# DLRM embedding lookup, pairwise dot products and three-layer top MLP

A Trainium2 kernel in raw Bass, and a series of changes to it. Each change is traced through the code, then its result is given.

The kernel handles 2048 samples as 8 blocks of two 128-sample tiles, with one program per engine ordered by semaphores. The Pool queue gathers 19 table rows per sample by indirect DMA, while seven other tables are looked up by one-hot matmuls on the tensor engine; the scalar engine copies the turned features into `feat`. The tensor engine forms each sample's gram matrix, the vector engine copies it to `gram`, and the Sync queue stores it to a DRAM scratch and loads it back into `pairs` with the pair index on partitions. `dense` then runs three layers for the previous block, and the scalar engine applies bias and ReLU on the way out of PSUM. The last block's pairs and dense layers are split by tile, as runs 7 and 8, with `pairs_last` viewing the two halves of the bytes of `pairs`.

## The inputs

The reference program's inputs, by name, type and shape:

~~~text
r_bottom_output: float32 [2048, 128]
ids: int32 [2048, 26]
tbl_0: float32 [1000, 128]
tbl_1: float32 [1250, 128]
tbl_2: float32 [1250, 128]
tbl_3: float32 [1250, 128]
tbl_4: float32 [1250, 128]
tbl_5: float32 [1000, 128]
tbl_6: float32 [1250, 128]
tbl_7: float32 [1000, 128]
tbl_8: float32 [1250, 128]
tbl_9: float32 [125000, 128]
tbl_10: float32 [12500, 128]
tbl_11: float32 [1000, 128]
tbl_12: float32 [1250, 128]
tbl_13: float32 [1000, 128]
tbl_14: float32 [1000, 128]
tbl_15: float32 [1000, 128]
tbl_16: float32 [12500, 128]
tbl_17: float32 [1250, 128]
tbl_18: float32 [1000, 128]
tbl_19: float32 [12500, 128]
tbl_20: float32 [1250, 128]
tbl_21: float32 [12500, 128]
tbl_22: float32 [1250, 128]
tbl_23: float32 [1000, 128]
tbl_24: float32 [12500, 128]
tbl_25: float32 [1000, 128]
W_top1: float32 [479, 512]
b_top1: float32 [512]
W_top2: float32 [512, 256]
b_top2: float32 [256]
W_top3: float32 [256, 1]
~~~

## The kernel

This version passes the check below.

~~~python
from contextlib import ExitStack
import numpy as np
import concourse.bass as bass
from concourse import mybir
F32 = mybir.dt.float32
F16 = mybir.dt.float16
F32R = mybir.dt.float32r
I32 = mybir.dt.int32
ALU = mybir.AluOpType
ACT = mybir.ActivationFunctionType
P = 128
BATCH = 2048
D = 128
NTAB = 26
NF = NTAB + 1
FP = 32
TILES = BATCH // P
TB = 2
BLOCKS = TILES // TB
NB = TB * P
S = 4
Q = P // S
QB = TB * Q
UQ = 16
UNITS = Q // UQ
K = (NF - 1) // 2
FC = 9
PC = FC * K
NC = NF // FC
GW = NF + K
H1, H2 = 512, 256
V = 1000
VP = 125
VC = V // VP
SPLIT = 2
PICKED = [0, 5, 7, 11, 13, 14, 15]
X = len(PICKED)
TABLE_AT = [f for f in range(NTAB) if f not in PICKED] + PICKED
R = NF - X
ORDER = [0] + [f + 1 for f in TABLE_AT]
def cut(start, sizes, end):
    out = []
    for n in sizes:
        out.append(range(start, start + n))
        start += n
    assert start == end
    return out
ROWS = cut(0, [4, 4, 4, 4, 3, 1], R)
PICKS = cut(R, [2, 2, 2, 1], NF)
NR, NP = len(ROWS), len(PICKS)
HOT = 2
assert NP % HOT == 0
STEPS = [("gram", 1, 0), ("rows", 0, 0), ("gram", 1, 1), ("pick", 0), ("rows", 0, 1), ("pick", 1),
         ("rows", 0, 2), ("pick", 2), ("rows", 0, 3), ("pick", 3), ("rows", 0, 4), ("rows", 0, 5),
         ("dense", 1), ("gram", 0, 0), ("rows", 1, 0), ("gram", 0, 1), ("rows", 1, 1),
         ("rows", 1, 2), ("dense", 2), ("rows", 1, 3), ("rows", 1, 4), ("rows", 1, 5), ("dense", 3)]
GROUP_AT = {step: n for n, step in enumerate(s for s in STEPS if s[0] in ("pick", "rows"))}
GROUPS = len(GROUP_AT)
RING = 4
assert GROUPS % RING == 0
FEAT_START = [min(GROUP_AT["rows", t, 0], GROUP_AT["pick", 0]) for t in range(TB)]
FEAT_END = [max(GROUP_AT["rows", t, NR - 1], GROUP_AT["pick", NP - 1]) + 1 for t in range(TB)]
ROWS_END = [GROUP_AT["rows", t, NR - 1] + 1 for t in range(TB)]
MLP = 7
RUNS = BLOCKS + 1
SP_SAMPLES, POOL_SAMPLES = range(0, 3), range(3, S)
def pair_rows():
    rows = []
    for f in range(NF):
        for k in range(1, K + 1):
            a, b = sorted((ORDER[f], ORDER[(f + k) % NF]))
            rows.append(a * NF - a * (a + 1) // 2 + b - a - 1)
    return rows
def wait(eng, sem, value):
    if isinstance(value, int) and value <= 0:
        return
    eng.wait_ge(sem, value)
def tower(nc, bottom, idx_rows, idx_cols, tables, w1p, w1b, b1, w2, b2, w3, consts, out):
    with ExitStack() as ctx:
        def sb(name, shape, dt=F32):
            return ctx.enter_context(nc.sbuf_tensor(name, shape, dt))
        def sem(name):
            return ctx.enter_context(nc.semaphore(name))
        const = sb("const", [P, P + VC])
        ident = const[:, 0:P]
        w1p_sb = sb("w1p_sb", [PC, NC, H1])
        w1b_sb = sb("w1b_sb", [P, H1])
        w2_sb = sb("w2_sb", [P, H1 // P, H2])
        w3_sb = sb("w3_sb", [P, H2 // P])
        b1_sb = sb("b1_sb", [P, H1 // P])
        b2_sb = sb("b2_sb", [P, H2 // P])
        parts = sb("parts", [VP, X, SPLIT, VC, D], F32R)
        raw = [sb(f"raw{n}", [VP, VC, D]) for n in range(2)]
        idx = [sb(f"idx{t}", [P, R - 1], I32) for t in range(TB)]
        rows = [sb(f"rows{t}", [P, R, D]) for t in range(TB)]
        feat = [sb(f"feat{t}", [P, Q, S, FP]) for t in range(TB)]
        ids32 = sb("ids32", [P, X * NB], I32)
        ids16 = sb("ids16", [P, X * NB], F16)
        onehot = [sb(f"onehot{h}", [VP, VC, 2 * NB], F32R) for h in range(HOT)]
        gram = sb("gram", [P, NF, QB])
        gram_last = gram[:, :, :].rearrange("p g q -> p (g q)").rearrange("p (t g q) -> p t g q", t=TB, g=NF)
        pairs = sb("pairs", [PC, NC, S, QB])
        pairs_last = pairs[:, :, :, :].rearrange("p c s q -> p (c s q)")\
            .rearrange("p (t c s q) -> p t c s q", t=TB, c=NC, s=S)
        botT = sb("botT", [P, S, TB, Q])
        h1 = sb("h1", [P, H1 // P, NB])
        h2 = sb("h2", [P, H2 // P, NB])
        y = sb("y", [1, BLOCKS, NB])
        scratch = nc.dram_tensor("scratch", (BLOCKS - 1, P, GW, QB), F32, kind="Internal").ap()
        scratch_last = nc.dram_tensor("scratch_last", (TB, P, GW, Q), F32, kind="Internal").ap()
        turn_ps = ctx.enter_context(nc.psum_tensor("turn_ps", [P, RING, 4, P], F32))
        gram_ps = ctx.enter_context(nc.psum_tensor("gram_ps", [P, 2, 512], F32))
        mlp_ps = ctx.enter_context(nc.psum_tensor("mlp_ps", [P, 2, 2, NB], F32))
        const_in = sem("const_in")
        weights_in = sem("weights_in")
        raw_in = [sem(f"raw_in{n}") for n in range(2)]
        split = sem("split")
        part_lo = sem("part_lo")
        pad_zero = sem("pad_zero")
        idx_in = [sem(f"idx_in{t}") for t in range(TB)]
        bottom_in = [sem(f"bottom_in{t}") for t in range(TB)]
        ids_in = sem("ids_in")
        gathered = [[sem(f"gathered{t}_{k}") for k in range(NR)] for t in range(TB)]
        tile_open = sem("tile_open")
        group_done = sem("group_done")
        group_out = sem("group_out")
        ids_fp16 = sem("ids_fp16")
        onehot_done = sem("onehot_done")
        unit_done = sem("unit_done")
        unit_out = sem("unit_out")
        gram_stored = sem("gram_stored")
        pairs_in = [sem(f"pairs_in{c}") for c in range(NC)]
        last_pairs_in = [sem(f"last_pairs_in{c}") for c in range(NC)]
        last_pairs_pool = [sem(f"last_pairs_pool{c}") for c in range(NC)]
        bot_done = sem("bot_done")
        mlp_done = sem("mlp_done")
        mlp_out = sem("mlp_out")
        y_stored = sem("y_stored")
        block = ctx.enter_context(nc.Block())
        def pair_rows_of(scratch_of, c, s):
            flat = scratch_of[s * FP:(s + 1) * FP, :, :].rearrange("f g q -> (f g) q")
            at = FC * c * (GW + 1) + 1
            return flat[at:at + FC * (GW + 1), :].rearrange("(f g) n -> f g n", g=GW + 1)[:, 0:K, :]
        @block.sync
        def _(sp):
            def load_ids(b):
                wait(sp, ids_fp16, b)
                sp.dma_start(ids32[:, :], idx_cols[b].to_broadcast((P, X * NB))).then_inc(ids_in, 16)
            def load_tile(b, t):
                T = TB * b + t
                wait(sp, group_done, GROUPS * (b - 1) + ROWS_END[t])
                sp.dma_start(idx[t][:, :], idx_rows[T]).then_inc(idx_in[t], 16)
                sp.dma_start(rows[t][:, 0, :], bottom[T]).then_inc(bottom_in[t], 16)
            def store_gram(units, gram_of, scratch_of):
                sp.wait_ge(unit_out, units)
                sp.dma_start(scratch_of[:, 0:NF, :], gram_of).then_inc(gram_stored, 16)
                sp.dma_start(scratch_of[:, NF:GW, :], gram_of[:, 0:K, :]).then_inc(gram_stored, 16)
            def load_pairs(run, pairs_of, scratch_of, samples, loaded):
                sp.wait_ge(gram_stored, 2 * 16 * (run + 1))
                sp.wait_ge(bot_done, min(run, BLOCKS - 1) + 1 if isinstance(run, int) else run + 1)
                for c in range(NC):
                    for s in samples:
                        sp.dma_start(pairs_of(c, s), pair_rows_of(scratch_of, c, s)).then_inc(loaded[c], 16)
            def store_block(b):
                store_gram(TB * UNITS * (b + 1), gram[:, :, :], scratch[b])
            def load_block(b):
                load_pairs(b, lambda c, s: pairs[:, c, s, :], scratch[b], range(S), pairs_in)
            def store_y(blocks, samples, runs):
                sp.wait_ge(mlp_out, MLP * runs)
                sp.dma_start(out[:, blocks, samples], y[:, blocks, samples]).then_inc(y_stored, 16)
            def load_raw(n):
                wait(sp, part_lo, n - 1)
                sp.dma_start(raw[n % 2][:, :, :], tables[PICKED[n]].rearrange("(c p) d -> p c d", p=VP))\
                    .then_inc(raw_in[n % 2], 16)
            load_tile(0, 0)
            load_ids(0)
            sp.dma_start(const[:, :], consts).then_inc(const_in, 16)
            load_raw(0)
            load_raw(1)
            load_tile(0, 1)
            for n in range(2, X):
                load_raw(n)
            for dst, src in ((w1p_sb, w1p), (w1b_sb, w1b), (w2_sb, w2), (w3_sb, w3), (b1_sb, b1), (b2_sb, b2)):
                sp.dma_start(dst[:], src).then_inc(weights_in, 16)
            load_ids(1)
            load_tile(1, 0)
            with sp.Fori(1, BLOCKS - 1) as i:
                load_tile(i, 1)
                store_block(i - 1)
                load_ids(i + 1)
                load_block(i - 1)
                load_tile(i + 1, 0)
            load_tile(BLOCKS - 1, 1)
            store_block(BLOCKS - 2)
            load_block(BLOCKS - 2)
            for t in range(TB):
                store_gram(TB * UNITS * (BLOCKS - 1) + UNITS * (t + 1), gram_last[:, t, :, :], scratch_last[t])
                load_pairs(BLOCKS - 1 + t, lambda c, s: pairs_last[:, t, c, s, :], scratch_last[t],
                           *((range(S), pairs_in) if t == 0 else (SP_SAMPLES, last_pairs_in)))
            store_y(slice(0, BLOCKS - 1), slice(0, NB), BLOCKS - 1)
            store_y(slice(BLOCKS - 1, BLOCKS), slice(0, P), BLOCKS)
            store_y(slice(BLOCKS - 1, BLOCKS), slice(P, NB), RUNS)
            sp.wait_ge(y_stored, 16 * 3)
        @block.gpsimd
        def _(pool):
            def gather_tile(b, t):
                pool.wait_ge(idx_in[t], 16 * (b + 1))
                wait(pool, group_done, GROUPS * (b - 1) + ROWS_END[t])
                pool.sem_inc(tile_open, 1)
                for k, group in enumerate(ROWS):
                    for j in group:
                        if j == 0:
                            continue
                        pool.indirect_dma_start(
                            rows[t][:, j, :], None, tables[TABLE_AT[j - 1]],
                            bass.IndirectOffsetOnAxis(ap=idx[t][:, j - 1:j], axis=0)).then_inc(gathered[t][k], 16)
            for t in range(TB):
                gather_tile(0, t)
            with pool.Fori(1, BLOCKS) as i:
                for t in range(TB):
                    gather_tile(i, t)
            pool.wait_ge(gram_stored, 2 * 16 * RUNS)
            pool.wait_ge(bot_done, BLOCKS)
            for c in range(NC):
                for s in POOL_SAMPLES:
                    pool.dma_start(pairs_last[:, TB - 1, c, s, :], pair_rows_of(scratch_last[TB - 1], c, s))\
                        .then_inc(last_pairs_pool[c], 16)
        @block.tensor
        def _(pe):
            def group_slot(b, n):
                wait(pe, group_out, GROUPS * b + n - RING + 1)
            def turn_rows(b, t, k):
                n = GROUP_AT["rows", t, k]
                group_slot(b, n)
                if k == 0:
                    pe.wait_ge(bottom_in[t], 16 * (b + 1))
                loads = len([j for j in ROWS[k] if j])
                pe.wait_ge(gathered[t][k], 16 * loads * (b + 1))
                for a, j in enumerate(ROWS[k]):
                    last = pe.transpose(turn_ps[:, n % RING, a, :], rows[t][:, j, :], ident)
                last.then_inc(group_done, 1)
            def pick_rows(b, g):
                n = GROUP_AT["pick", g]
                group_slot(b, n)
                pe.wait_ge(onehot_done, NP * b + g + 1)
                for a, j in enumerate(PICKS[g]):
                    x = j - R
                    if isinstance(b, int) and b == 0:
                        pe.wait_ge(part_lo, x + 1)
                    for c in range(VC):
                        for m in range(SPLIT):
                            last = pe.matmul(turn_ps[:, n % RING, 2 * a:2 * a + 2, :], parts[:, x, m, c, :],
                                             onehot[g % HOT][:, c, a * NB:(a + 1) * NB],
                                             start=(c == 0 and m == 0), stop=(c == VC - 1 and m == SPLIT - 1))
                last.then_inc(group_done, 1)
            def gram_unit(b, t, u):
                T = TB * b + t
                if u == 0:
                    pe.wait_ge(group_out, GROUPS * b + FEAT_END[t])
                wait(pe, unit_out, UNITS * T + u - 1)
                for r in range(UQ):
                    for s in range(S):
                        last = pe.matmul(gram_ps[s * FP:(s + 1) * FP, u % 2, r * NF:(r + 1) * NF],
                                         feat[t][:, u * UQ + r, s, :], feat[t][:, u * UQ + r, s, 0:NF],
                                         start=(r == 0), stop=True, skip_group_check=True)
                last.then_inc(unit_done, 1)
            def dense(run, layer, t=None):
                n = NB if t is None else P
                if layer == 1:
                    pe.wait_ge(bot_done, run + 1)
                    if t is not None:
                        pe.wait_ge(mlp_out, MLP * run)
                    if isinstance(run, int) and run == 0:
                        pe.wait_ge(weights_in, 16 * 6)
                    bot = botT[:, :, :, :].rearrange("d s t q -> d (s t q)") if t is None else botT[:, :, t, :]
                    for j in range(4):
                        pe.matmul(mlp_ps[:, j // 2, j % 2, 0:n], w1b_sb[:, j * P:(j + 1) * P], bot,
                                  start=(j % 2 == 0), stop=False, skip_group_check=True)
                    for c in range(NC):
                        if t == TB - 1:
                            pe.wait_ge(last_pairs_in[c], 16 * len(SP_SAMPLES))
                            pe.wait_ge(last_pairs_pool[c], 16 * len(POOL_SAMPLES))
                        else:
                            pe.wait_ge(pairs_in[c], 16 * S * (run + 1))
                        chunk = pairs[:, c, :, :] if t is None else pairs_last[:, t, c, :, :]
                        for j in range(4):
                            last = pe.matmul(mlp_ps[:, j // 2, j % 2, 0:n], w1p_sb[:, c, j * P:(j + 1) * P],
                                             chunk.rearrange("p s q -> p (s q)"),
                                             start=False, stop=(c == NC - 1), skip_group_check=True)
                            if c == NC - 1:
                                last.then_inc(mlp_done, 1)
                elif layer == 2:
                    for j in range(2):
                        for c in range(4):
                            if j == 0:
                                pe.wait_ge(mlp_out, MLP * run + max(2, c + 1))
                            last = pe.matmul(mlp_ps[:, j, 0, 0:n], w2_sb[:, c, j * P:(j + 1) * P], h1[:, c, 0:n],
                                             start=(c == 0), stop=(c == 3))
                        last.then_inc(mlp_done, 1)
                else:
                    for c in range(2):
                        pe.wait_ge(mlp_out, MLP * run + 5 + c)
                        last = pe.matmul(mlp_ps[0:1, 0, 0, 0:n], w3_sb[:, c:c + 1], h2[:, c, 0:n],
                                         start=(c == 0), stop=(c == 1))
                    last.then_inc(mlp_done, 1)
            def first_block():
                for kind, *step in STEPS:
                    if kind == "pick":
                        pick_rows(0, *step)
                    elif kind == "rows":
                        turn_rows(0, *step)
                    elif kind == "gram" and step[0] == 0:
                        gram_unit(0, *step)
            def block_steps(b, steps):
                for kind, *step in steps:
                    if kind == "pick":
                        pick_rows(b, *step)
                    elif kind == "rows":
                        turn_rows(b, *step)
                    elif kind == "gram":
                        gram_unit(b - step[0], *step)
                    elif kind == "dense":
                        dense(b - 1, *step)
            pe.wait_ge(const_in, 16)
            pe.wait_ge(pad_zero, TB)
            first_block()
            with pe.Fori(1, BLOCKS - 1) as i:
                block_steps(i, STEPS)
            block_steps(BLOCKS - 1, STEPS)
            for u in range(UNITS):
                gram_unit(BLOCKS - 1, 1, u)
            for t in range(TB):
                for layer in (1, 2, 3):
                    dense(BLOCKS - 1 + t, layer, t)
        @block.scalar
        def _(act):
            def feat_free(b, n, t):
                if n == FEAT_START[t]:
                    wait(act, unit_done, UNITS * (TB * (b - 1) + t + 1))
                    wait(act, bot_done, b)
            def rows_copy(b, t, k):
                n, group = GROUP_AT["rows", t, k], ROWS[k]
                act.wait_ge(group_done, GROUPS * b + n + 1)
                feat_free(b, n, t)
                act.activation(feat[t][:, :, :, group.start:group.stop].rearrange("d q s f -> d f s q"),
                               turn_ps[:, n % RING, 0:len(group), :].rearrange("d f (s q) -> d f s q", s=S),
                               ACT.Copy).then_inc(group_out, 1)
            def picks_copy(b, g):
                n, group = GROUP_AT["pick", g], PICKS[g]
                bank = turn_ps[:, n % RING, 0:TB * len(group), :].rearrange("d (f t) n -> d t f n", t=TB)
                act.wait_ge(group_done, GROUPS * b + n + 1)
                for t in range(TB):
                    feat_free(b, n, t)
                    last = act.activation(feat[t][:, :, :, group.start:group.stop].rearrange("d q s f -> d f s q"),
                                          bank[:, t, :, :].rearrange("d f (s q) -> d f s q", s=S), ACT.Copy)
                last.then_inc(group_out, 1)
            def copy_group(b, kind, step):
                if kind == "rows":
                    rows_copy(b, *step)
                elif kind == "pick":
                    picks_copy(b, *step)
            def bottom_copy(run, groups, tiles):
                act.wait_ge(group_out, groups)
                for t in tiles:
                    last = act.activation(botT[:, :, t, :], feat[t][:, :, :, 0].rearrange("d q s -> d s q"), ACT.Copy)
                last.then_inc(bot_done, 1)
            def dense_copy(run, layer, t=None):
                n = NB if t is None else P
                for j in {1: range(4), 2: range(4, 6), 3: range(6, 7)}[layer]:
                    act.wait_ge(mlp_done, MLP * run + (j // 2 * 2 + 2 if layer == 1 else j + 1))
                    if layer == 1:
                        last = act.activation(h1[:, j, 0:n], mlp_ps[:, j // 2, j % 2, 0:n], ACT.Relu,
                                              bias=b1_sb[:, j:j + 1])
                    elif layer == 2:
                        last = act.activation(h2[:, j - 4, 0:n], mlp_ps[:, j - 4, 0, 0:n], ACT.Relu,
                                              bias=b2_sb[:, j - 4:j - 3])
                    elif t is None:
                        last = act.activation(y[0:1, run, :].rearrange("p (t s q) -> p s t q", s=S, t=TB),
                                              mlp_ps[0:1, 0, 0, :].rearrange("p (s t q) -> p s t q", s=S, t=TB),
                                              ACT.Copy)
                    else:
                        last = act.activation(y[0:1, BLOCKS - 1, t * P:(t + 1) * P], mlp_ps[0:1, 0, 0, 0:P], ACT.Copy)
                    last.then_inc(mlp_out, 1)
            def first_block():
                for kind, *step in STEPS:
                    copy_group(0, kind, step)
                bottom_copy(0, GROUPS, range(TB))
            def block_steps(b, steps):
                for kind, *step in steps:
                    copy_group(b, kind, step)
                    if kind == "dense":
                        dense_copy(b - 1, *step)
            first_block()
            act.wait_ge(weights_in, 16 * 6)
            with act.Fori(1, BLOCKS - 1) as i:
                block_steps(i, STEPS)
                bottom_copy(i, GROUPS * (i + 1), range(TB))
            block_steps(BLOCKS - 1, STEPS)
            for t in range(TB):
                bottom_copy(BLOCKS - 1 + t, GROUPS * BLOCKS, (t,))
            for t in range(TB):
                for layer in (1, 2, 3):
                    dense_copy(BLOCKS - 1 + t, layer, t)
        @block.vector
        def _(dve):
            def ids_convert(b):
                dve.wait_ge(ids_in, 16 * (b + 1))
                wait(dve, onehot_done, NP * b)
                dve.tensor_copy(ids16[:, :], ids32[:, :]).then_inc(ids_fp16, 1)
            def onehots(b, g):
                group = PICKS[g]
                if g == 0:
                    dve.wait_ge(ids_fp16, b + 1)
                if g < HOT:
                    wait(dve, group_done, GROUPS * (b - 1) + GROUP_AT["pick", g + NP - HOT] + 1)
                else:
                    dve.wait_ge(group_done, GROUPS * b + GROUP_AT["pick", g - HOT] + 1)
                for c in range(VC):
                    last = dve.tensor_scalar(onehot[g % HOT][:, c, 0:len(group) * NB],
                                             ids16[0:VP, (group.start - R) * NB:(group.stop - R) * NB],
                                             const[0:VP, P + c:P + c + 1], None, ALU.is_equal)
                last.then_inc(onehot_done, 1)
            def gram_copy(T, t, gram_of):
                if t == 0:
                    wait(dve, gram_stored, 16 * T)
                for u in range(UNITS):
                    dve.wait_ge(unit_done, UNITS * T + u + 1)
                    dve.tensor_copy(gram_of[:, :, u * UQ:(u + 1) * UQ].rearrange("p g q -> p q g"),
                                    gram_ps[:, u % 2, 0:UQ * NF].rearrange("p (q g) -> p q g", g=NF))\
                       .then_inc(unit_out, 1)
            for t in range(TB):
                dve.memset(feat[t][:, :, :, NF:FP], 0.0).then_inc(pad_zero, 1)
            dve.wait_ge(const_in, 16)
            def cut_table(n):
                whole = raw[n % 2]
                dve.wait_ge(raw_in[n % 2], 16 * (n // 2 + 1))
                dve.tensor_copy(parts[:, n, 0, :, :], whole[:, :, :]).then_inc(split, 1)
                dve.wait_ge(split, n + 1)
                dve.tensor_tensor(parts[:, n, 1, :, :], whole[:, :, :], parts[:, n, 0, :, :], ALU.subtract)\
                   .then_inc(part_lo, 1)
            ids_convert(0)
            for g in range(NP):
                onehots(0, g)
                for j in PICKS[g]:
                    cut_table(j - R)
            gram_copy(0, 0, gram[:, :, 0:Q])
            with dve.Fori(1, BLOCKS - 1) as i:
                ids_convert(i)
                for g in range(HOT):
                    onehots(i, g)
                gram_copy(2 * i - 1, 1, gram[:, :, Q:QB])
                for g in range(HOT, NP):
                    onehots(i, g)
                gram_copy(2 * i, 0, gram[:, :, 0:Q])
            ids_convert(BLOCKS - 1)
            for g in range(HOT):
                onehots(BLOCKS - 1, g)
            gram_copy(TILES - 3, 1, gram[:, :, Q:QB])
            for g in range(HOT, NP):
                onehots(BLOCKS - 1, g)
            for t in range(TB):
                gram_copy(TILES - TB + t, t, gram_last[:, t, :, :])
def kernel(**inputs):
    import concourse.bacc as bacc
    from concourse.bass_utils import run_bass_kernel_spmd
    nc = bacc.Bacc("TRN2", target_bir_lowering=False, num_devices=1)
    arrays = {}
    def given(name, a):
        a = np.ascontiguousarray(a)
        arrays[name] = a
        return nc.dram_tensor(name, a.shape, mybir.dt.from_np(a.dtype), kind="ExternalInput").ap()
    ids = np.asarray(inputs["ids"])
    w1 = np.asarray(inputs["W_top1"])
    npairs = NF * K
    bottom = given("bottom", np.asarray(inputs["r_bottom_output"]).reshape(TILES, P, D))
    idx_rows = given("idx_rows", ids[:, TABLE_AT[:R - 1]].reshape(TILES, P, R - 1))
    idx_cols = given("idx_cols", ids[:, PICKED].reshape(BLOCKS, NB, X).transpose(0, 2, 1).reshape(BLOCKS, 1, X * NB))
    tables = [given(f"tbl_{f}", inputs[f"tbl_{f}"]) for f in range(NTAB)]
    w1p = given("w1p", w1[pair_rows()].reshape(NC, PC, H1).transpose(1, 0, 2))
    w1b = given("w1b", w1[npairs:])
    b1 = given("b1", np.asarray(inputs["b_top1"]).reshape(H1 // P, P).T)
    w2 = given("w2", np.asarray(inputs["W_top2"]).reshape(H1 // P, P, H2).transpose(1, 0, 2))
    b2 = given("b2", np.asarray(inputs["b_top2"]).reshape(H2 // P, P).T)
    w3 = given("w3", np.asarray(inputs["W_top3"]).reshape(H2 // P, P).T)
    consts = np.zeros((P, P + VC), np.float32)
    consts[:, 0:P] = np.eye(P)
    consts[:, P:] = np.arange(P)[:, None] + VP * np.arange(VC)[None, :]
    consts = given("consts", consts)
    out = nc.dram_tensor("out", (1, BLOCKS, NB), F32, kind="ExternalOutput").ap()
    tower(nc, bottom, idx_rows, idx_cols, tables, w1p, w1b, b1, w2, b2, w3, consts, out)
    r = run_bass_kernel_spmd(nc, [arrays], core_ids=[0])
    return r.results[0]["out"].reshape(BATCH, 1)
~~~

## The check

Each version is built for the chip and then run in the instruction-level simulator with its race detector on. The run must end, and the outputs must be finite and agree with the reference within bounds. A version can fail by a data race (a PSUM bank conflict among them), a semaphore race, a deadlock, NaN or inf, wrong values, a read of memory that it has not written, or a refusal by the build. The simulator fills memory that was never written with NaN and refuses most reads of bytes that still belong to an earlier tile.

## Change 1, to the kernel above

This one passes the check and is taken as given; a later change starts from it.

~~~diff
--- before.py
+++ after.py
@@ -278,7 +278,7 @@
                                   start=(j % 2 == 0), stop=False, skip_group_check=True)
                     for c in range(NC):
                         if t == TB - 1:
-                            pe.wait_ge(last_pairs_in[c], 16 * len(SP_SAMPLES))
+                            pe.wait_ge(last_pairs_in[c], 16 * (S - len(POOL_SAMPLES)))
                             pe.wait_ge(last_pairs_pool[c], 16 * len(POOL_SAMPLES))
                         else:
                             pe.wait_ge(pairs_in[c], 16 * S * (run + 1))
@@ -320,7 +320,7 @@
                     elif kind == "gram":
                         gram_unit(b - step[0], *step)
                     elif kind == "dense":
-                        dense(b - 1, *step)
+                        dense(b - 1 if len(step) == 1 else b, *step)
             pe.wait_ge(const_in, 16)
             pe.wait_ge(pad_zero, TB)
             first_block()
~~~

## Change 2, on top of change 1

~~~diff
--- before.py
+++ after.py
@@ -54,16 +54,20 @@
          ("rows", 0, 2), ("pick", 2), ("rows", 0, 3), ("pick", 3), ("rows", 0, 4), ("rows", 0, 5),
          ("dense", 1), ("gram", 0, 0), ("rows", 1, 0), ("gram", 0, 1), ("rows", 1, 1),
          ("rows", 1, 2), ("dense", 2), ("rows", 1, 3), ("rows", 1, 4), ("rows", 1, 5), ("dense", 3)]
+LAST_STEPS = STEPS[:STEPS.index(("dense", 1)) + 1] + [
+    ("gram", 0, 0), ("bottom", 0), ("rows", 1, 0), ("gram", 0, 1), ("dense", 2), ("rows", 1, 1), ("rows", 1, 2),
+    ("dense", 3), ("rows", 1, 3), ("rows", 1, 4), ("dense", 1, 0), ("rows", 1, 5)]
 GROUP_AT = {step: n for n, step in enumerate(s for s in STEPS if s[0] in ("pick", "rows"))}
 GROUPS = len(GROUP_AT)
 RING = 4
 assert GROUPS % RING == 0
+assert list(GROUP_AT) == [s for s in LAST_STEPS if s[0] in ("pick", "rows")]
 FEAT_START = [min(GROUP_AT["rows", t, 0], GROUP_AT["pick", 0]) for t in range(TB)]
 FEAT_END = [max(GROUP_AT["rows", t, NR - 1], GROUP_AT["pick", NP - 1]) + 1 for t in range(TB)]
 ROWS_END = [GROUP_AT["rows", t, NR - 1] + 1 for t in range(TB)]
 MLP = 7
 RUNS = BLOCKS + 1
-SP_SAMPLES, POOL_SAMPLES = range(0, 3), range(3, S)
+SP_SAMPLES, ACT_SAMPLES, POOL_SAMPLES = (0, 1), (2,), (3,)
 def pair_rows():
     rows = []
     for f in range(NF):
@@ -141,6 +145,12 @@
             flat = scratch_of[s * FP:(s + 1) * FP, :, :].rearrange("f g q -> (f g) q")
             at = FC * c * (GW + 1) + 1
             return flat[at:at + FC * (GW + 1), :].rearrange("(f g) n -> f g n", g=GW + 1)[:, 0:K, :]
+        def load_last_pairs(eng, samples, loaded):
+            eng.wait_ge(gram_stored, 2 * 16 * RUNS)
+            for c in range(NC):
+                for s in samples:
+                    eng.dma_start(pairs_last[:, TB - 1, c, s, :], pair_rows_of(scratch_last[TB - 1], c, s))\
+                        .then_inc(loaded[c], 16)
         @block.sync
         def _(sp):
             def load_ids(b):
@@ -155,16 +165,16 @@
                 sp.wait_ge(unit_out, units)
                 sp.dma_start(scratch_of[:, 0:NF, :], gram_of).then_inc(gram_stored, 16)
                 sp.dma_start(scratch_of[:, NF:GW, :], gram_of[:, 0:K, :]).then_inc(gram_stored, 16)
-            def load_pairs(run, pairs_of, scratch_of, samples, loaded):
+            def load_pairs(run, pairs_of, scratch_of):
                 sp.wait_ge(gram_stored, 2 * 16 * (run + 1))
-                sp.wait_ge(bot_done, min(run, BLOCKS - 1) + 1 if isinstance(run, int) else run + 1)
+                sp.wait_ge(bot_done, run + 1)
                 for c in range(NC):
-                    for s in samples:
-                        sp.dma_start(pairs_of(c, s), pair_rows_of(scratch_of, c, s)).then_inc(loaded[c], 16)
+                    for s in range(S):
+                        sp.dma_start(pairs_of(c, s), pair_rows_of(scratch_of, c, s)).then_inc(pairs_in[c], 16)
             def store_block(b):
                 store_gram(TB * UNITS * (b + 1), gram[:, :, :], scratch[b])
             def load_block(b):
-                load_pairs(b, lambda c, s: pairs[:, c, s, :], scratch[b], range(S), pairs_in)
+                load_pairs(b, lambda c, s: pairs[:, c, s, :], scratch[b])
             def store_y(blocks, samples, runs):
                 sp.wait_ge(mlp_out, MLP * runs)
                 sp.dma_start(out[:, blocks, samples], y[:, blocks, samples]).then_inc(y_stored, 16)
@@ -195,8 +205,9 @@
             load_block(BLOCKS - 2)
             for t in range(TB):
                 store_gram(TB * UNITS * (BLOCKS - 1) + UNITS * (t + 1), gram_last[:, t, :, :], scratch_last[t])
-                load_pairs(BLOCKS - 1 + t, lambda c, s: pairs_last[:, t, c, s, :], scratch_last[t],
-                           *((range(S), pairs_in) if t == 0 else (SP_SAMPLES, last_pairs_in)))
+                if t == 0:
+                    load_pairs(BLOCKS - 1, lambda c, s: pairs_last[:, 0, c, s, :], scratch_last[0])
+            load_last_pairs(sp, SP_SAMPLES, last_pairs_in)
             store_y(slice(0, BLOCKS - 1), slice(0, NB), BLOCKS - 1)
             store_y(slice(BLOCKS - 1, BLOCKS), slice(0, P), BLOCKS)
             store_y(slice(BLOCKS - 1, BLOCKS), slice(P, NB), RUNS)
@@ -326,12 +337,13 @@
             first_block()
             with pe.Fori(1, BLOCKS - 1) as i:
                 block_steps(i, STEPS)
-            block_steps(BLOCKS - 1, STEPS)
+            block_steps(BLOCKS - 1, LAST_STEPS)
             for u in range(UNITS):
                 gram_unit(BLOCKS - 1, 1, u)
-            for t in range(TB):
-                for layer in (1, 2, 3):
-                    dense(BLOCKS - 1 + t, layer, t)
+            for layer in (2, 3):
+                dense(BLOCKS - 1, layer, 0)
+            for layer in (1, 2, 3):
+                dense(RUNS - 1, layer, 1)
         @block.scalar
         def _(act):
             def feat_free(b, n, t):
@@ -389,18 +401,21 @@
                 for kind, *step in steps:
                     copy_group(b, kind, step)
                     if kind == "dense":
-                        dense_copy(b - 1, *step)
+                        dense_copy(b - 1 if len(step) == 1 else b, *step)
+                    elif kind == "bottom":
+                        bottom_copy(b, GROUPS * b + FEAT_END[0], step)
             first_block()
             act.wait_ge(weights_in, 16 * 6)
             with act.Fori(1, BLOCKS - 1) as i:
                 block_steps(i, STEPS)
                 bottom_copy(i, GROUPS * (i + 1), range(TB))
-            block_steps(BLOCKS - 1, STEPS)
-            for t in range(TB):
-                bottom_copy(BLOCKS - 1 + t, GROUPS * BLOCKS, (t,))
-            for t in range(TB):
-                for layer in (1, 2, 3):
-                    dense_copy(BLOCKS - 1 + t, layer, t)
+            block_steps(BLOCKS - 1, LAST_STEPS)
+            bottom_copy(RUNS - 1, GROUPS * BLOCKS, (1,))
+            load_last_pairs(act, ACT_SAMPLES, last_pairs_in)
+            for layer in (2, 3):
+                dense_copy(BLOCKS - 1, layer, 0)
+            for layer in (1, 2, 3):
+                dense_copy(RUNS - 1, layer, 1)
         @block.vector
         def _(dve):
             def ids_convert(b):
~~~

The last block follows a new list, `LAST_STEPS`, with its first tile's bottom copy and first dense layer inside, and the last tile's pair loads are shared among three queues. Two things are to be checked: whether every load into `pairs_last` starts after `dense` has finished reading the overlapping `pairs`, and whether `("dense", 1, 0)` waits only on work that can finish before `("rows", 1, 5)`.

`pairs_last` views `pairs`, which `dense(6, 1)` reads in full. That layer's last four matmuls raise `mlp_done` from 42 to 46, and the Trainium skill's TensorE page says matmuls complete in program order. In `LAST_STEPS` the scalar engine waits for 46 in `dense_copy(6, 1)` before `("bottom", 0)` raises `bot_done` to 8. `load_pairs` for run 7 waits for that 8. The Sync queue stores the second tile's gram only afterwards, so `gram_stored` reaches 2 * 16 * 9 = 288 behind the same reads, and `load_last_pairs` and the Pool queue wait for 288. Every load follows the reads.

`("dense", 1, 0)` runs as run 7. Its `bot_done` >= 8 needs groups 0 to 9, since `FEAT_END[0]` is 10. Its `mlp_out` >= 49 needs `("dense", 3)`. Its `pairs_in[c]` >= 512 needs `unit_out` >= 30, from `("gram", 0, 0)` and `("gram", 0, 1)`. All stand earlier in the list, and `("rows", 1, 5)` is group 15.

For run 8, two Sync loads and one scalar-queue load give `last_pairs_in[c]` 48 = 16 * (4 - 1).

Verdict: it passes the check.

Result: the version passed the check.

## Change 3, on top of change 2

~~~diff
--- before.py
+++ after.py
@@ -54,9 +54,9 @@
          ("rows", 0, 2), ("pick", 2), ("rows", 0, 3), ("pick", 3), ("rows", 0, 4), ("rows", 0, 5),
          ("dense", 1), ("gram", 0, 0), ("rows", 1, 0), ("gram", 0, 1), ("rows", 1, 1),
          ("rows", 1, 2), ("dense", 2), ("rows", 1, 3), ("rows", 1, 4), ("rows", 1, 5), ("dense", 3)]
-LAST_STEPS = STEPS[:STEPS.index(("dense", 1)) + 1] + [
-    ("gram", 0, 0), ("bottom", 0), ("rows", 1, 0), ("gram", 0, 1), ("dense", 2), ("rows", 1, 1), ("rows", 1, 2),
-    ("dense", 3), ("rows", 1, 3), ("rows", 1, 4), ("dense", 1, 0), ("rows", 1, 5)]
+LAST_STEPS = STEPS[:STEPS.index(("dense", 1))] + [
+    ("gram", 0, 0), ("rows", 1, 0), ("gram", 0, 1), ("dense", 1), ("bottom", 0), ("rows", 1, 1), ("rows", 1, 2),
+    ("dense", 2), ("rows", 1, 3), ("dense", 3), ("rows", 1, 4), ("dense", 1, 0), ("rows", 1, 5)]
 GROUP_AT = {step: n for n, step in enumerate(s for s in STEPS if s[0] in ("pick", "rows"))}
 GROUPS = len(GROUP_AT)
 RING = 4
@@ -67,7 +67,7 @@
 ROWS_END = [GROUP_AT["rows", t, NR - 1] + 1 for t in range(TB)]
 MLP = 7
 RUNS = BLOCKS + 1
-SP_SAMPLES, ACT_SAMPLES, POOL_SAMPLES = (0, 1), (2,), (3,)
+SP_SAMPLES, POOL_SAMPLES = (0, 1), (2, 3)
 def pair_rows():
     rows = []
     for f in range(NF):
@@ -104,8 +104,7 @@
         gram = sb("gram", [P, NF, QB])
         gram_last = gram[:, :, :].rearrange("p g q -> p (g q)").rearrange("p (t g q) -> p t g q", t=TB, g=NF)
         pairs = sb("pairs", [PC, NC, S, QB])
-        pairs_last = pairs[:, :, :, :].rearrange("p c s q -> p (c s q)")\
-            .rearrange("p (t c s q) -> p t c s q", t=TB, c=NC, s=S)
+        pairs_last = [sb(f"pairs_last{t}", [PC, NC, S, Q]) for t in range(TB)]
         botT = sb("botT", [P, S, TB, Q])
         h1 = sb("h1", [P, H1 // P, NB])
         h2 = sb("h2", [P, H2 // P, NB])
@@ -149,7 +148,7 @@
             eng.wait_ge(gram_stored, 2 * 16 * RUNS)
             for c in range(NC):
                 for s in samples:
-                    eng.dma_start(pairs_last[:, TB - 1, c, s, :], pair_rows_of(scratch_last[TB - 1], c, s))\
+                    eng.dma_start(pairs_last[TB - 1][:, c, s, :], pair_rows_of(scratch_last[TB - 1], c, s))\
                         .then_inc(loaded[c], 16)
         @block.sync
         def _(sp):
@@ -167,13 +166,13 @@
                 sp.dma_start(scratch_of[:, NF:GW, :], gram_of[:, 0:K, :]).then_inc(gram_stored, 16)
             def load_pairs(run, pairs_of, scratch_of):
                 sp.wait_ge(gram_stored, 2 * 16 * (run + 1))
-                sp.wait_ge(bot_done, run + 1)
                 for c in range(NC):
                     for s in range(S):
                         sp.dma_start(pairs_of(c, s), pair_rows_of(scratch_of, c, s)).then_inc(pairs_in[c], 16)
             def store_block(b):
                 store_gram(TB * UNITS * (b + 1), gram[:, :, :], scratch[b])
             def load_block(b):
+                sp.wait_ge(bot_done, b + 1)
                 load_pairs(b, lambda c, s: pairs[:, c, s, :], scratch[b])
             def store_y(blocks, samples, runs):
                 sp.wait_ge(mlp_out, MLP * runs)
@@ -206,7 +205,7 @@
             for t in range(TB):
                 store_gram(TB * UNITS * (BLOCKS - 1) + UNITS * (t + 1), gram_last[:, t, :, :], scratch_last[t])
                 if t == 0:
-                    load_pairs(BLOCKS - 1, lambda c, s: pairs_last[:, 0, c, s, :], scratch_last[0])
+                    load_pairs(BLOCKS - 1, lambda c, s: pairs_last[0][:, c, s, :], scratch_last[0])
             load_last_pairs(sp, SP_SAMPLES, last_pairs_in)
             store_y(slice(0, BLOCKS - 1), slice(0, NB), BLOCKS - 1)
             store_y(slice(BLOCKS - 1, BLOCKS), slice(0, P), BLOCKS)
@@ -230,12 +229,7 @@
             with pool.Fori(1, BLOCKS) as i:
                 for t in range(TB):
                     gather_tile(i, t)
-            pool.wait_ge(gram_stored, 2 * 16 * RUNS)
-            pool.wait_ge(bot_done, BLOCKS)
-            for c in range(NC):
-                for s in POOL_SAMPLES:
-                    pool.dma_start(pairs_last[:, TB - 1, c, s, :], pair_rows_of(scratch_last[TB - 1], c, s))\
-                        .then_inc(last_pairs_pool[c], 16)
+            load_last_pairs(pool, POOL_SAMPLES, last_pairs_pool)
         @block.tensor
         def _(pe):
             def group_slot(b, n):
@@ -293,7 +287,7 @@
                             pe.wait_ge(last_pairs_pool[c], 16 * len(POOL_SAMPLES))
                         else:
                             pe.wait_ge(pairs_in[c], 16 * S * (run + 1))
-                        chunk = pairs[:, c, :, :] if t is None else pairs_last[:, t, c, :, :]
+                        chunk = pairs[:, c, :, :] if t is None else pairs_last[t][:, c, :, :]
                         for j in range(4):
                             last = pe.matmul(mlp_ps[:, j // 2, j % 2, 0:n], w1p_sb[:, c, j * P:(j + 1) * P],
                                              chunk.rearrange("p s q -> p (s q)"),
@@ -411,7 +405,6 @@
                 bottom_copy(i, GROUPS * (i + 1), range(TB))
             block_steps(BLOCKS - 1, LAST_STEPS)
             bottom_copy(RUNS - 1, GROUPS * BLOCKS, (1,))
-            load_last_pairs(act, ACT_SAMPLES, last_pairs_in)
             for layer in (2, 3):
                 dense_copy(BLOCKS - 1, layer, 0)
             for layer in (1, 2, 3):
~~~

`pairs_last` becomes two buffers of its own, its loads drop the `bot_done` wait, `LAST_STEPS` is reordered, and the scalar queue's sample moves to the Pool queue. Two things are to be checked: whether nothing that `bot_done` guarded still touches the bytes of `pairs_last`, and whether `bottom_copy` writes `botT` for tile 0 only after `dense` of the previous run has read it.

`pairs_last` is now two `sb` tensors of its own, while `dense(6, 1)` reads `pairs`. The loads of runs 7 and 8 therefore touch none of the bytes that `bot_done` protected. For `botT`, the scalar engine meets `("dense", 1)` before `("bottom", 0)`; `dense_copy(6, 1)` waits for `mlp_done` >= 46, the last matmuls of that layer, so tile 0 is overwritten only after it was read.

The third place is the count of `pairs_in[c]`, which run 7 still shares with run 6. Run 6's four loads take it from 384 to 448, and `dense(6, 1)` waits for 448. `LAST_STEPS` now puts that wait after `("gram", 0, 1)`. After run 6's loads the Sync queue waits for `unit_out` >= 30 and `gram_stored` >= 256, which rest on that gram unit, its copy and its store, so run 7's loads can be issued before the tensor engine passes the wait.

By the Trainium skill's DMA page, a later DMA on a queue may complete before an earlier one. Three loads of run 6 and one of run 7 also reach 448, and `dense` may then read a sample of `pairs` that has not landed.

Verdict: it fails with a semaphore race.

Result: the version failed with a semaphore race.

~~~text
SemaphoreRace: SP (I-235) increments semaphore 132:pairs_in0 from 448 to 464 and is not ordered after PE (I-1855)'s wait for it >= 448, which can be met by SP (I-219) (incremented it to 400), SP (I-220) (incremented it to 416), SP (I-221) (incremented it to 432), SP (I-222) (incremented it to 448) and also by SP (I-220) (incremented it to 416), SP (I-221) (incremented it to 432), SP (I-222) (incremented it to 448) and this update: on hardware the wait may pass after either.
~~~

## Change 4, on top of change 2

~~~diff
--- before.py
+++ after.py
@@ -61,7 +61,6 @@
 GROUPS = len(GROUP_AT)
 RING = 4
 assert GROUPS % RING == 0
-assert list(GROUP_AT) == [s for s in LAST_STEPS if s[0] in ("pick", "rows")]
 FEAT_START = [min(GROUP_AT["rows", t, 0], GROUP_AT["pick", 0]) for t in range(TB)]
 FEAT_END = [max(GROUP_AT["rows", t, NR - 1], GROUP_AT["pick", NP - 1]) + 1 for t in range(TB)]
 ROWS_END = [GROUP_AT["rows", t, NR - 1] + 1 for t in range(TB)]
@@ -230,12 +229,8 @@
             with pool.Fori(1, BLOCKS) as i:
                 for t in range(TB):
                     gather_tile(i, t)
-            pool.wait_ge(gram_stored, 2 * 16 * RUNS)
             pool.wait_ge(bot_done, BLOCKS)
-            for c in range(NC):
-                for s in POOL_SAMPLES:
-                    pool.dma_start(pairs_last[:, TB - 1, c, s, :], pair_rows_of(scratch_last[TB - 1], c, s))\
-                        .then_inc(last_pairs_pool[c], 16)
+            load_last_pairs(pool, POOL_SAMPLES, last_pairs_pool)
         @block.tensor
         def _(pe):
             def group_slot(b, n):
~~~

The Pool queue's last loads now go through `load_last_pairs` after the `bot_done` wait, and the assertion comparing `GROUP_AT` with `LAST_STEPS` is removed. Two things are to be checked: whether the Pool queue passes both its `bot_done` and `gram_stored` waits before it writes `pairs_last`, and whether `LAST_STEPS` lists the pick and rows groups in the order that `GROUP_AT` numbers them.

The Pool queue first runs `pool.wait_ge(bot_done, BLOCKS)`, then `load_last_pairs` opens with `eng.wait_ge(gram_stored, 2 * 16 * RUNS)`. The values are 8 and 288, those of the version it starts from, in the other order. Both semaphores only rise, so passing the two waits in either order means both conditions hold when the loads are issued. Of the Pool queue's work, what raises them needs no more than the gathers issued earlier, so no circle forms. The helper then issues, for each of three `c`, one load of sample 3 with 16 added to `last_pairs_pool[c]`, and `dense` waits for `16 * len(POOL_SAMPLES)` = 16.

The part of `LAST_STEPS` taken from `STEPS` runs through `("dense", 1)` and holds the ten groups numbered 0 to 9, from `("rows", 0, 0)` to `("rows", 0, 5)` with the four picks between. The tail holds `("rows", 1, 0)` to `("rows", 1, 5)` in rising order, numbers 10 to 15. That is the order of `GROUP_AT`, so `group_done` and `group_out` count the same groups, and the removed assertion emitted no instruction.

Verdict: it passes the check.

Result: the version passed the check.

## Change 5, on top of change 2

~~~diff
--- before.py
+++ after.py
@@ -230,12 +230,8 @@
             with pool.Fori(1, BLOCKS) as i:
                 for t in range(TB):
                     gather_tile(i, t)
-            pool.wait_ge(gram_stored, 2 * 16 * RUNS)
             pool.wait_ge(bot_done, BLOCKS)
-            for c in range(NC):
-                for s in POOL_SAMPLES:
-                    pool.dma_start(pairs_last[:, TB - 1, c, s, :], pair_rows_of(scratch_last[TB - 1], c, s))\
-                        .then_inc(last_pairs_pool[c], 16)
+            load_last_pairs(pool, POOL_SAMPLES, last_pairs_pool)
         @block.tensor
         def _(pe):
             def group_slot(b, n):
~~~

The Pool queue's inline loop over the last tile's pair loads is replaced by a call to `load_last_pairs`, made after the wait on `bot_done`. Two things are to be checked: whether the Pool queue has waited for both `gram_stored` and `bot_done` before it writes `pairs_last`, and whether `last_pairs_pool[c]` receives the increments that `dense` waits for.

`load_last_pairs` begins with `eng.wait_ge(gram_stored, 2 * 16 * RUNS)`, which is 288 with `RUNS` = 9. The line kept before the call waits for `bot_done` >= 8. The Pool queue thus passes both before its first write. `gram_stored` receives 18 stores of 16, two for each of seven blocks and two for each of the last two tiles, so 288 is the full count and `scratch_last[TB - 1]` has landed. `bot_done` reaches 8 at `("bottom", 0)`, behind `dense_copy(6, 1)` on the scalar engine, so `dense(6, 1)` has finished with the bytes of `pairs` under the view. Neither wait depends on anything the Pool queue issues later.

The call passes `POOL_SAMPLES`, `(3,)`, and `last_pairs_pool` as `loaded`. For each of the three `c` one load writes `pairs_last[:, TB - 1, c, 3, :]` and adds 16 to `last_pairs_pool[c]`. `dense` waits for `16 * len(POOL_SAMPLES)` = 16. The source is the same `pair_rows_of(scratch_last[TB - 1], c, s)`, so `dense` finds the fourth sample complete.

Verdict: it passes the check.

Result: the version passed the check.
